# A change to a kernel

A Trainium2 kernel in raw Bass. Each change is traced through the code before it is run; then its result is given, and at the end why.

## The inputs

The reference program's inputs, by name, type and shape:

~~~text
L0_attn_x: float32 [2, 1024, 128]
L0_attn_Wq: float32 [128, 128]
L0_attn_Wk: float32 [128, 128]
L0_attn_Wv: float32 [128, 128]
L0_attn_Wo: float32 [128, 128]
L0_attn_W_down_kv: float32 [128, 32]
L0_attn_W_up_k: float32 [32, 128]
L0_attn_W_up_v: float32 [32, 128]
L0_ffn_router_w: float32 [160, 128]
L0_ffn_expert_bias: float32 [160]
L0_ffn_w_gate: float32 [160, 64, 128]
L0_ffn_w_down: float32 [160, 128, 64]
L0_ffn_w_gate_shared: float32 [64, 128]
L0_ffn_w_down_shared: float32 [128, 64]
L1_attn_M_init: float32 [128, 128]
L1_attn_eta_w: float32 [128]
L1_attn_eta_b: float32 [1]
L1_attn_alpha_w: float32 [128]
L1_attn_alpha_b: float32 [1]
L1_attn_gate_w: float32 [128]
L1_attn_gate_b: float32 [1]
L1_attn_vg_w1: float32 [128, 128]
L1_attn_vg_w2: float32 [128, 128]
L1_ffn_gate_w: float32 [8, 128]
L1_ffn_w13_weight: float32 [8, 512, 128]
L1_ffn_w2_weight: float32 [8, 128, 256]
~~~

## The kernel

This version passes the check below. Parts that the changes do not touch are left out, as marked.

~~~python
from contextlib import ExitStack
import concourse.bass as bass
import numpy as np
from concourse import mybir
F32 = mybir.dt.float32
BF16 = mybir.dt.bfloat16
F32R = mybir.dt.float32r
I32 = mybir.dt.int32
ALU = mybir.AluOpType
ACT = mybir.ActivationFunctionType
AX = mybir.AxisListType
P = 128
B, S, D = 2, 1024, 128
T = B * S
NT = T // P
G = 4
GW = T // G
TPG = NT // G
H, HD = 16, 8
NH = B * H
QT = S // P
# ... lines 22 to 27 left out
NE, EI, TOPK = 160, 64, 8
MT_N = NE * EI // P
ROUTED = 2.5
CB = 4
# ... lines 32 to 38 left out
RING = 8
# ... lines 40 to 42 left out
class Link:
    def __init__(self, eng, sem):
        self.eng, self.sem, self.n, self.turn = eng, sem, 0, 0
    def sign(self, ins):
        ins.then_inc(self.sem, 1)
        self.n += 1
        return ins
    def wait(self):
        self.eng.wait_ge(self.sem, self.n + self.turn)
# ... lines 52 to 57 left out
def build(nc, a, out):
    with ExitStack() as ctx:
        def sb(name, shape, dt=F32):
            return ctx.enter_context(nc.sbuf_tensor(name, shape, dt))
        def sem(name):
            return ctx.enter_context(nc.semaphore(name))
# ... lines 64 to 70 left out
        def bank(n):
            return wide[n // 2][:, (n % 2) * 512:(n % 2) * 512 + 512]
        x = sb("x", [P, NT, D])
        xn = sb("xn", [P, NT, D])
        xnT = sb("xnT", [P, T])
# ... lines 76 to 78 left out
        ident = sb("ident", [P, P])
        half = sb("half", [P, NT])
# ... lines 81 to 100 left out
        k_stack = [[sb(f"k_stack{s}{u}", [P, S], BF16) for u in range(2)] for s in range(2)]
        v_cur = [sb(f"v_cur{u}", [P, QT, 32]) for u in range(2)]
        ring = sb("ring", [P, RING * S])
# ... lines 104 to 121 left out
        evac = [sb(f"evac{u}", [P, GW]) for u in range(2)]
        o_sum = [sb(f"o_sum{u}", [P, QT // 2, 2, HD + 1]) for u in range(2)]
        o_inv = sb("o_inv", [P, 2, QT])
        sc = [ring[:, u * S:(u + 1) * S] for u in range(2)]
        pr = [ring[:, (2 + u) * S:(3 + u) * S] for u in range(2)]
        prT = [ring[:, (4 + u) * S:(5 + u) * S] for u in range(2)]
        row = sb("row", [P, 2, 4])
        oT = big[:, 0:T]
        w_router = sb("w_router", [P, NE])
        b_router = sb("b_router", [P, NE])
# ... lines 132 to 140 stand in the diff
        cb = [ring[:, u * T:(u + 1) * T] for u in range(CB)]
        xh = sb("xh", [P, T], F32R)
        xl = sb("xl", [P, T], F32R)
        raw_pairs = (3, 2)
        w_raw = [big[:, 3 * S:3 * S + 6 * D], big[:, 3 * S + 6 * D:3 * S + 13 * D]]
        w_parts = sb("w_parts", [P, CB * 6 * D], F32R)
        staged = [xh, xl]
# ... lines 148 to 151 left out
        def up_parts(u):
            return [w_parts[:, u * 4 * D + k * D:u * 4 * D + (k + 1) * D] for k in range(2)]
        def down_parts(u):
            return [w_parts[:, u * 4 * D + (2 + k) * D:u * 4 * D + (3 + k) * D] for k in range(2)]
# ... lines 156 to 161 stand in the diff
        accT = big[:, 0:T]
        w_tok = sb("w_tok", [P, 3])
        b_tok = sb("b_tok", [P, 3])
        m0 = sb("m0", [P, D])
# ... lines 166 to 168 left out
        ones = sb("ones", [P, P])
        root = sb("root", [P, NT])
        state = [sb(f"state{b}", [P, 2 * D]) for b in range(B)]
        kept = [ring[:, 7 * S + b * 2 * D:7 * S + (b + 1) * 2 * D] for b in range(B)]
# ... lines 173 to 208 left out
        c_dram = dram("c_rows", [NE, T], F32)
# ... lines 210 to 223 left out
        xnT_ready = sem("xnT_ready")
# ... lines 225 to 251 left out
        first_half = sem("first_half")
        whole = sem("whole")
        corner_done = sem("corner_done")
        exp_done = sem("exp_done")
        pv_done = sem("pv_done")
        v_loaded = sem("v_loaded")
        evac_ready = sem("evac_ready")
# ... lines 259 to 272 stand in the diff
        y_psum = sem("y_psum")
        x_ready = sem("x_ready")
        w3_loaded = sem("w3_loaded")
        logit2_psum = sem("logit2_psum")
# ... lines 277 to 284 left out
        w_saved = [sem(f"w_saved{u}") for u in range(2)]
# ... lines 286 to 321 left out
        norm_psum = sem("norm_psum")
        norm_sq = sem("norm_sq")
        norm_ready = sem("norm_ready")
        mem_psum = sem("mem_psum")
# ... lines 326 to 340 stand in the diff
        hl_ready = sem("hl_ready")
        moe_zero = sem("moe_zero")
        raw_loaded = [sem(f"raw_loaded{u}") for u in range(2)]
        parts_loaded = [sem(f"parts_loaded{u}") for u in range(CB)]
# ... lines 345 to 363 left out
        def logits1(g):
            return wide[2 + g % 2][:].rearrange("p (b e) -> p b e", b=2)[:, :, 0:2 * NE]
        block = ctx.enter_context(nc.Block())
        @block.sync
        def _(sp):
            for g in range(G):
                ts = slice(g * TPG, (g + 1) * TPG)
                sp.dma_start(x[:, ts, :], x_dram(a["x"])[:, ts, :]).then_inc(x_loaded, 16)
# ... lines 372 to 374 left out
            for dst, src in ((w_router[:], a["w_router"]), (w_shared[:], a["w_shared"]), (wd_shared[:], a["wd_shared"]),
                             (b_router[:], bass.AP(a["b_router"].tensor, 0, [[0, P], [1, NE]]))):
                sp.dma_start(dst, src).then_inc(w1_loaded, 16)
            sp.dma_start(b_pair[:], bass.AP(a["b_tok"].tensor, 0, [[1, 2], [1, 1]])).then_inc(w2_loaded, 16)
            sp.dma_start(b_tok[:], bass.AP(a["b_tok"].tensor, 0, [[0, P], [1, 3]])).then_inc(w2_loaded, 16)
# ... lines 380 to 383 left out
            def load_raw(i, u):
                n, w = raw_pairs[u], a["w_exp"]
                sp.dma_start(w_raw[u][:, 0:n * 2 * D].rearrange("p (m n) -> p m n", m=n),
                             w[bass.ds(i * 5 + 3 * u, n), :, :].rearrange("m p n -> p m n")).then_inc(raw_loaded[u], 16)
# ... lines 388 to 390 left out
            def save_parts(i, u):
                n = raw_pairs[u]
                sp.wait_ge(w_split, i * 2 + (u + 1))
                sp.dma_start(w_dram[bass.ds(i * 5 + 3 * u, n), :, :].rearrange("m p n -> p m n"),
                             staged[u][:, 0:n * 4 * D].bitcast(F32).rearrange("p (m n) -> p m n", m=n)).then_inc(w_saved[u], 16)
                if u == 1:
                    sp.dma_start(w2_dram[bass.ds(i, 1), :, :].rearrange("m p n -> p (m n)"), xl[:, 8 * D:14 * D].bitcast(F32))\
                        .then_inc(w_saved[1], 16)
            for u in range(2):
                load_raw(0, u)
            def load_stacks(n, u):
                for v in range(2):
# ... lines 403 to 405 left out
                    for i in range(3):
                        sp.dma_start(k_stack[v][u][i * 3 * HD:(i + 1) * 3 * HD, :],
                                     bass.AP(k_dram[v].tensor, n * (3 * HD * S), [[S, 3 * HD], [1, S]])).then_inc(stacks_loaded[u], 16)
# ... lines 409 to 454 left out
            with sp.Else():
# ... lines 456 to 458 left out
                with sp.Fori(0, NH // 2 - 1) as i:
                    next_heads(i, s_psum)
            for u in range(2):
                save_parts(NH // 2 - 1, u)
            def load_pair(m, u):
                sp.dma_start(w_parts[:, u * 4 * D:u * 4 * D + 2 * D].bitcast(F32), w_dram[bass.ds(m, 1), :, 0:2 * D].rearrange("m p n -> p (m n)"))\
                    .then_inc(parts_loaded[u], 16)
                sp.dma_start(w_parts[:, u * 4 * D + 2 * D:(u + 1) * 4 * D].bitcast(F32),
                             bass.AP(w_dram.tensor, m * (P * 4 * D) + 2 * D, [[4 * D, EI], [EI * 4 * D, 2], [1, 2 * D]]))\
                    .then_inc(parts_loaded[u], 16)
# ... lines 469 to 476 stand in the diff
                        .then_inc(cb_loaded[2 * u + h], 16)
            sp.wait_ge(w_saved[0], 16 + NH // 2 * 16)
            sp.wait_ge(w_saved[1], 16 + NH // 2 * 32)
            for u in range(CB):
# ... lines 481 to 497 stand in the diff
            for u in range(CB):
                load_ffn(u, u)
            sp.wait_ge(c2T_ready, 2)
            sp.dma_start(c2_dram, c2T).then_inc(c_saved, 16)
            sp.wait_ge(c_saved, (2 * G + 1) * 16)
# ... lines 503 to 512 left out
            for g in range(G):
                ts = slice(g * TPG, (g + 1) * TPG)
                sp.wait_ge(x_ready, G * 3 + g + 1)
                sp.dma_start(x_dram(out)[:, ts, :], x[:, ts, :]).then_inc(stored, 16)
            sp.wait_ge(stored, 16 * G)
        @block.gpsimd
        def _(pool):
# ... lines 520 to 538 left out
            def norm(k):
                for g in range(G):
                    ts = slice(g * TPG, (g + 1) * TPG)
                    pool.wait_ge(var_ready, G * k + g + 1)
                    link(pool.tensor_scalar(rstd[:, ts], mv[:, ts, 1], EPS, None, ALU.add))
                    pool.tensor_tensor(rstd[:, ts], rstd[:, ts], half[:, ts], ALU.pow).then_inc(rstd_ready, 1)
            norm(0)
            def late_part(k):
                g, s_ = 2 + k // 4, k % 4
                part, cols = late_parts[k], slice(g % 2 * GW, (g % 2 + 1) * GW)
# ... lines 549 to 554 left out
                pool.tensor_tensor(part[:, 2, :], late_f, part[:, 1, :], ALU.subtract).then_inc(late_ready, 1)
# ... lines 556 to 631 left out
            pool.sem_inc(moe_zero, 1)
# ... lines 633 to 636 left out
            link.wait()
# ... lines 638 to 647 left out
            link.wait()
            pool.sem_inc(ffn_zero, 1)
            norm(2)
            for h in range(2):
                ts = slice(h * NT // 2, (h + 1) * NT // 2)
                link(pool.tensor_tensor(inv_norm[:, ts], mv[:, ts, 1], rstd[:, ts], ALU.mult))
                link(pool.tensor_tensor(inv_norm[:, ts], inv_norm[:, ts], rstd[:, ts], ALU.mult))
                link(pool.tensor_scalar(inv_norm[:, ts], inv_norm[:, ts], float(D), NORM_EPS * NORM_EPS, ALU.mult, ALU.max))
                pool.tensor_tensor(inv_norm[:, ts], inv_norm[:, ts], half[:, ts], ALU.pow).then_inc(root_ready, 1)
# ... lines 657 to 659 left out
            norm(3)
        @block.scalar
        def _(act):
            link = Link(act, act_link)
            act.wait_ge(table, 1)
            link(act.activation(fold[:, 0, :], time, ACT.Exp, scale=-DECAY))
            act.activation(fold[:, 1, :], time, ACT.Exp, scale=DECAY).then_inc(folds_ready, 1)
            act.wait_ge(table, 2)
# ... lines 668 to 687 stand in the diff
            for n, (to, from_) in enumerate(((w_T, bank(7)[:, 0:P]), (a_T, bank(7)[0:LAT, P:2 * P]), (a_up, bank(7)[:, 2 * P:4 * P]))):
                act.wait_ge(w_up_psum, n + 1)
                act.activation(to, from_, ACT.Copy).then_inc(w_up_ready, 1)
            def take_xnT(g):
                act.wait_ge(xnT_psum, g + 1)
                act.activation(xnT[:, g * GW:(g + 1) * GW], bank(g % 2), ACT.Copy).then_inc(xnT_ready, 1)
            def take_qk(g):
                act.wait_ge(q_psum, g + 1)
                act.activation(qk_f[g][:, 0, :], bank(2 + g % 2), ACT.Copy, scale=SCALE).then_inc(q_ready, 1)
                act.wait_ge(k_psum, g + 1)
                act.activation(qk_f[g][:, 1, :], bank(4 + g % 2), ACT.Copy).then_inc(k_ready, 1)
            def take_v(g):
                act.wait_ge(v_psum, g + 1)
                b, t0 = g // 2, (g % 2) * TPG
# ... lines 702 to 705 left out
            def cast_q(g, i):
                act.wait_ge(q_folded, q_folds[g][i])
                act.activation(parts[g][:, 0:2, i, :], folded_q[g], ACT.Copy).then_inc(q_cast, 1)
            def cast_k(g, i):
                act.wait_ge(k_folded, 3 * g + i + 1)
                act.activation(parts[g][:, 2:4, i, :], folded_k[g], ACT.Copy).then_inc(k_cast, 1)
# ... lines 712 to 740 left out
            with act.If(fast == 1):
                act.sem_inc(exp_done, CREDIT)
                with act.Fori(0, NH // 2) as i:
                    for c in range(2 * QT):
# ... lines 745 to 748 left out
                        act.activation(ring[:, c % RING * S:(c % RING + 1) * S], wide[c % 2][:], ACT.Exp,
                                       bias=minus_bound[:]).then_inc(exp_done, 1)
            with act.Else():
# ... lines 752 to 754 left out
                act.activation(decay[:], decay[:], ACT.Exp, scale=-DECAY).then_inc(table, 1)
                act.activation(unfold[:], distance, ACT.Exp, scale=-DECAY).then_inc(table, 1)
                act.sem_inc(exp_ready, CREDIT)
                act.sem_inc(prT_ready, CREDIT)
                with act.Fori(0, NH // 2) as i:
                    for c in range(2 * QT + 1):
                        if c < 2 * QT:
                            n = i * (2 * QT) + c
                            ready(act, max_ready, n)
                            free(act, prT_psum, n)
                            free(act, o_ready, n)
                            act.activation(pr[c % 2], sc[c % 2], ACT.Exp, bias=row[:, c % 2, 1:2],
                                           accum_out=row[:, c % 2, 2:3]).then_inc(exp_ready, 1)
                        if c >= 1:
                            n = i * (2 * QT) + (c - 1)
                            ready(act, prT_psum, n)
                            free(act, o_psum, n)
                            act.activation(prT[(c - 1) % 2], wide[2][:], ACT.Copy).then_inc(prT_ready, 1)
# ... lines 773 to 795 stand in the diff
                ready(act, weighted, n - 1)
                act.wait_ge(done, n + CREDIT)
                act.activation(hh[(c - 1) % 2][:], hidden, ACT.Copy).then_inc(split, 1)
            with act.Fori(0, MT_N // 2) as i:
                for c in range(2 * G):
                    n = i * (2 * G) + c
                    ready(act, z_psum, n)
                    act.activation(bank(4 + c % ZB), bank(4 + c % ZB), ACT.Silu).then_inc(silu_ready, 1)
                    high_part(n, c, bank(4 + (c - 1) % ZB), hid_ready, down_done, hh_ready)
            high_part(MT_N * G, 0, bank(4 + ZB - 1), hid_ready, down_done, hh_ready)
            for g in range(G):
                act.wait_ge(acc_done, 1)
                act.activation(accT[:, g * GW:(g + 1) * GW], bank(g), ACT.Copy).then_inc(accT_ready, 1)
            act.wait_ge(fold_psum, 1)
            link(act.activation(vg2_cat[:, 0:D], vg2T[:], ACT.Copy, scale=1.0 / CH))
# ... lines 811 to 817 stand in the diff
            act.activation(by_chunk[:, 0, :], bank(4)[:, 0:B * NCH], ACT.Sigmoid, bias=b_tok[:, 2:3]).then_inc(gate_row, 1)
            act.wait_ge(steps_ready, 1)
            for b in range(B):
                act.activation(kept[b], state[b][:], ACT.Copy, scale=steps[:, 0, b, 0:1]).then_inc(side_ready, 1)
            for n in range(NCH):
                act.wait_ge(scale_ready, n + 1)
                for b in range(B):
                    act.wait_ge(mz_psum[b], n + 1)
                    act.activation(silu_z[b][:], bank(b)[:, 0:CH], ACT.Silu, scale=m_norm[:, 3, b:b + 1],
# ... lines 827 to 829 left out
                    act.activation(m_sq[:, 0, :], state[0][:, 0:D], ACT.Square, accum_out=m_norm[:, 0, 0:1]).then_inc(side_ready, 1)
                for b in range(B):
                    act.wait_ge(out_psum[b], n + 1)
                    act.activation(out_sum[b][:], bank(4 + b)[:, CH:2 * CH], ACT.Copy).then_inc(side_ready, 1)
# ... lines 834 to 842 stand in the diff
            act.sem_inc(hh2_ready, CREDIT - 1)
            with act.Fori(0, NE2) as i:
                for c in range(2 * G):
                    n = i * (2 * G) + c
                    ready(act, gate_z, n)
                    free(act, gated_ready, n)
                    act.activation(act_out[c % 2], bank(4 + 2 * (c % 2)), ACT.Silu).then_inc(silu2_ready, 1)
                    high_part(n, c, hid[(c - 1) % 2], hid2_ready, down2_done, hh2_ready)
            high_part(FT_N * G, 0, hid[1], hid2_ready, down2_done, hh2_ready)
            for g in range(G):
                act.wait_ge(acc2_done, 1)
                act.activation(accT[:, g * GW:(g + 1) * GW], bank(g), ACT.Copy).then_inc(accT2_ready, 1)
        @block.tensor
        def _(pe):
            pe.wait_ge(consts, 1)
            def norm(k, read_group=None):
                for g in range(G):
                    n = G * k + g
                    pe.wait_ge(xn_ready, n + 1)
                    if g >= 2:
                        pe.wait_ge(xnT_ready, n - 1)
                    for t in range(TPG):
                        ins = pe.transpose(bank(n % 2)[:, t * P:(t + 1) * P], xn[:, g * TPG + t, :], ident[:])
                    ins.then_inc(xnT_psum, 1)
                    if read_group and g:
                        read_group(g - 1)
                if read_group:
                    read_group(G - 1)
# ... lines 871 to 875 left out
            pe.matmul(bank(7)[:, 0:P], wv[:], ident[:], start=False, stop=True).then_inc(w_up_psum, 1)
# ... lines 877 to 887 left out
            def products_of(g):
                cols = xnT[:, g * GW:(g + 1) * GW]
                pe.wait_ge(xnT_ready, g + 1)
# ... lines 891 to 895 left out
                pe.matmul(bank(2 + g % 2), wq[:], cols, start=True, stop=True).then_inc(q_psum, 1)
                pe.matmul(bank(4 + g % 2), a_up[:, 0:D], cols, start=True, stop=True).then_inc(k_psum, 1)
# ... lines 898 to 921 left out
            with pe.If(fast == 1):
# ... lines 923 to 955 left out
                def turn(n, u, half_):
# ... lines 957 to 961 left out
                    if half_ == 1:
                        ins.then_inc(evacT_psum, 1)
# ... lines 964 to 978 left out
            with pe.Else():
                pe.sem_inc(s_psum, CREDIT)
                pe.sem_inc(prT_psum, CREDIT)
                pe.sem_inc(o_psum, CREDIT)
                with pe.Fori(0, NH // 2) as i:
                    for c in range(2 * QT + 2):
                        if c < 2 * QT:
# ... lines 986 to 992 left out
                            ins.then_inc(s_psum, 1)
                        if 1 <= c < 2 * QT + 1:
# ... lines 995 to 999 left out
                            ins.then_inc(prT_psum, 1)
                        if c >= 2:
# ... lines 1002 to 1009 left out
                            ins.then_inc(o_psum, 1)
            pe.wait_ge(o_all, 1)
            for g in range(G):
                b, q0 = g // 2, (g % 2) * TPG
                if g >= 2:
                    pe.wait_ge(oT_ready, g - 1)
                for t in range(TPG):
                    ins = pe.transpose(bank(g % 2)[:, t * P:(t + 1) * P],
                                       o_heads[:, q0 + t, 1 + b * H:1 + (b + 1) * H, :].rearrange("p n d -> p (n d)"), ident[:])
                ins.then_inc(oT_psum, 1)
            for g in range(G):
                pe.wait_ge(oT_ready, g + 1)
                if g >= 2:
                    pe.wait_ge(x_ready, g - 1)
                for t in range(TPG):
# ... lines 1025 to 1064 stand in the diff
            pe.wait_ge(xl_ready, G)
            for opened in (z_psum, down_done, low_used):
                pe.sem_inc(opened, CREDIT)
            def three(out_, w, x_, stop, start=True):
                for k, (i, j) in enumerate(((0, 0), (1, 0), (0, 1))):
                    ins = pe.matmul(out_, w[i], x_[j], start=start and k == 0, stop=stop and k == 2,
                                    skip_group_check=not start)
                return ins
            def down_low(done_step, w, n, ready_low, opened=CREDIT):
                pe.wait_ge(ready_low, n + (2 + opened))
                return pe.matmul(bank(done_step % G), w[0], hl[done_step % 2][:], start=False, stop=False, skip_group_check=True)
            def down_high(done_step, w, n, ready_high):
                ready(pe, ready_high, n)
                for part in w:
                    ins = pe.matmul(bank(done_step % G), part, hh[done_step % 2][:], start=False, stop=False, skip_group_check=True)
# ... lines 1080 to 1082 left out
            pe.wait_ge(parts_loaded[CB - 1], 32)
            turn_ = CB * G
            with pe.Fori(0, MT_N // CB) as i:
                for c in range(turn_):
                    n, u, g = i * turn_ + c, c // G, c % G
                    cols = slice(g * GW, (g + 1) * GW)
# ... lines 1089 to 1091 left out
                    three(bank(4 + c % ZB), up_parts(u), (xh[:, cols], xl[:, cols]), True).then_inc(z_psum, 1)
# ... lines 1093 to 1113 left out
            def token_scalars(g):
                if g < G - 1:
                    spare(7, 2)
                pe.wait_ge(xnT_ready, 2 * G + g + 1)
                if g >= 2:
                    pe.wait_ge(tok_ready, g - 1)
                pe.matmul(bank(2 + g % 2)[0:2, :], w_tok[:, 0:2], xnT[:, g * GW:(g + 1) * GW], start=True, stop=True).then_inc(tok_psum, 1)
# ... lines 1121 to 1129 left out
            pe.transpose(bank(5)[:, 0:2 * C2], half_rows, ident[0:2 * C2, 0:2 * C2]).then_inc(km_psum, 1)
# ... lines 1131 to 1187 left out
            pe.wait_ge(parts_loaded[CB - 1], loaded2 + 16)
# ... lines 1189 to 1192 left out
            with pe.Fori(0, FT_N // CB) as i:
                for c in range(turn_):
                    n, u, g = i * turn_ + c, c // G, c % G
                    cols = slice(g * GW, (g + 1) * GW)
# ... lines 1197 to 1199 left out
                    three(bank(4 + 2 * (c % 2)), ffn_parts(u, 0), (xh[:, cols], xl[:, cols]), True).then_inc(gate_z, 1)
# ... lines 1201 to 1203 left out
                    three(bank(5 + 2 * (c % 2)), ffn_parts(u, 1), (xh[:, cols], xl[:, cols]), True).then_inc(up_z, 1)
# ... lines 1205 to 1215 left out
        def _(dve):
            link = Link(dve, dve_link)
            def norm(k):
                for g in range(G + 1):
                    if g < G:
                        tiles = range(g * TPG, (g + 1) * TPG)
                        if k == 0:
                            dve.wait_ge(x_loaded, 16 * G)
                        else:
                            dve.wait_ge(x_ready, G * (k - 1) + g + 1)
                        for t in tiles:
                            link.sign(dve.bn_stats(stats[:, t, :], x[:, t, :]))
                        link.wait()
                        for t in tiles:
                            ins = dve.bn_aggr(mv[:, t, :], stats[:, t, :])
                            if t < tiles[-1]:
                                link.sign(ins)
                        link.wait()
                        ins.then_inc(var_ready, 1)
                    if g >= 1:
                        tiles = range((g - 1) * TPG, g * TPG)
                        dve.wait_ge(rstd_ready, G * k + g)
                        for t in tiles:
                            ins = dve.tensor_scalar(xn[:, t, :], x[:, t, :], mv[:, t, 0:1], rstd[:, t:t + 1], ALU.subtract, ALU.mult)
                            if t < tiles[-1]:
# ... lines 1241 to 1252 stand in the diff
            for u in range(2):
                for v in range(2):
                    for stack in (q_stack, k_stack):
                        ins = dve.memset(stack[v][u][:], 0.0)
                        if (u, v, stack) != (1, 1, k_stack):
                            link.sign(ins)
            link.wait()
            ins.then_inc(stacks_zero, 1)
            norm(0)
            def twice(ap):
                return bass.AP(ap.tensor, ap.offset, [list(ap.ap[0]), [0, 2], [1, GW]])
            def fold_q(g):
# ... lines 1265 to 1267 left out
                dve.tensor_tensor(folded_q[g], twice(qk_f[g][:, 0, :]), fold[:, :, g * GW:(g + 1) * GW], ALU.mult).then_inc(q_folded, 1)
            def fold_k(g):
                dve.wait_ge(k_ready, g + 1)
                dve.tensor_tensor(folded_k[g], twice(qk_f[g][:, 1, :]), fold[:, :, g * GW:(g + 1) * GW], ALU.mult).then_inc(k_folded, 1)
            def rest_q(g, i):
                dve.wait_ge(q_cast, 2 * g + i + 1)
                to = folded_q[g] if i == 0 else parts[g][:, 0:2, 2, :]
                dve.tensor_tensor(to, folded_q[g], parts[g][:, 0:2, i, :], ALU.subtract).then_inc(q_folded, 1)
            def rest_k(g, i):
                dve.wait_ge(k_cast, 2 * g + i + 1)
                to = folded_k[g] if i == 0 else parts[g][:, 2:4, 2, :]
                dve.tensor_tensor(to, folded_k[g], parts[g][:, 2:4, i, :], ALU.subtract).then_inc(k_folded, 1)
# ... lines 1280 to 1302 left out
            dve.scalar_tensor_tensor(bound[0:1, 0:1], bound[0:1, 5:6], 0.0, bound[0:1, 6:7], ALU.mult, ALU.add).then_inc(bound_sq, 1)
# ... lines 1304 to 1313 left out
            with dve.If(fast == 1):
                flink = Link(dve, heads_link)
                dve.sem_inc(corner_done, CREDIT)
                dve.sem_inc(evac_ready, CREDIT)
                dve.sem_inc(head_ready, CREDIT)
# ... lines 1319 to 1329 left out
                def finish(n, u, part):
# ... lines 1331 to 1335 left out
                    elif part == 1:
                        flink.wait()
                        flink.sign(dve.reciprocal(o_inv[:, u, :].rearrange("p (t h) -> p t h", t=4), o_sum[u][:, :, :, HD]))
                    else:
                        flink.wait()
                        for h in range(2):
                            inv = o_inv[:, u, h:QT:2]
# ... lines 1343 to 1348 left out
                        flink.wait()
                        ins.then_inc(head_ready, 1)
# ... lines 1351 to 1371 left out
            with dve.Else():
                dve.wait_ge(table, 6)
                slink = Link(dve, heads_link)
                dve.sem_inc(s_clamped, CREDIT)
                dve.sem_inc(max_ready, CREDIT)
                dve.sem_inc(o_ready, CREDIT)
                with dve.Fori(0, NH // 2) as i:
                    per_turn = 2 * QT * 4
                    slink.turn = i * per_turn
                    for c in range(2 * QT + 2):
                        if c < 2 * QT:
# ... lines 1383 to 1386 left out
                            dve.tensor_tensor(sc[c % 2], wide[c % 2][:], unfold[:, at:at + S], ALU.mult).then_inc(s_clamped, 1)
# ... lines 1388 to 1391 left out
                            dve.tensor_scalar(row[:, c % 2, 1:2], row[:, c % 2, 0:1], -1.0, None, ALU.mult).then_inc(max_ready, 1)
                        if c >= 2:
                            n, u, q = i * (2 * QT) + (c - 2), (c - 2) // QT, (c - 2) % QT
                            ready(dve, exp_ready, n)
                            slink(dve.reciprocal(row[:, c % 2, 3:4], row[:, c % 2, 2:3]))
                            ready(dve, o_psum, n)
                            o_tile = o_heads[:, q, :, :].rearrange("p n d -> p (n d)")
                            dve.tensor_scalar(o_tile[:, bass.ds((i * 2 + (u + 1)) * HD, HD)], bank(6 + c % 2)[:, 0:HD],
                                              row[:, c % 2, 3:4], None, ALU.mult).then_inc(o_ready, 1)
                    assert slink.n == per_turn
                ready(dve, o_ready, NH * QT - 1)
                dve.sem_inc(o_all, 1)
            for g in range(G):
                ts = slice(g * TPG, (g + 1) * TPG)
                dve.wait_ge(y_psum, g + 1)
# ... lines 1407 to 1418 stand in the diff
                dve.wait_ge(gate_ready, g + 1)
# ... lines 1420 to 1438 stand in the diff
            def low_part(n, c, hidden, high_ready, done, split):
                ready(dve, high_ready, n - 1)
                dve.wait_ge(done, n + (1 + CREDIT))
                dve.tensor_tensor(hl[(c - 1) % 2][:], hidden, hh[(c - 1) % 2][:].bitcast(F32), ALU.subtract).then_inc(split, 1)
# ... lines 1443 to 1450 stand in the diff
            low_part(MT_N * G, 0, bank(4 + ZB - 1), hh_ready, low_used, hl_ready)
            for g in range(G):
                ts = slice(g * TPG, (g + 1) * TPG)
                dve.wait_ge(acc_psum, g + 1)
                dve.tensor_tensor(x[:, ts, :], x[:, ts, :], bank(4 + g).rearrange("p (t d) -> p t d", t=TPG), ALU.add)\
                    .then_inc(x_ready, 1)
            norm(2)
            def inverse_norms(h):
                ts = slice(h * NT // 2, (h + 1) * NT // 2)
# ... lines 1460 to 1467 left out
                link.wait()
                ins.then_inc(by_half_ready, 1)
            def chunk_sums(g):
                dve.wait_ge(tok_ready, g + 1)
                dve.tensor_reduce(tok_sum[:, g * GW // CH:(g + 1) * GW // CH],
                                  tok_rows[:, g * GW:(g + 1) * GW].rearrange("p (c t) -> p c t", t=CH), AX.X, ALU.add).then_inc(tok_sums, 1)
# ... lines 1474 to 1494 left out
            def take_out(n):
                for b in range(B):
                    dve.wait_ge(side_ready, B + 5 * n + (2 if n < NCH - 1 else 1) + b)
                    dve.scalar_tensor_tensor(memT[:, b * S + n * CH:b * S + (n + 1) * CH], bank(4 + b)[:, 0:CH], m_norm[:, 3, b:b + 1],
                                             out_sum[b][:], ALU.mult, ALU.add).then_inc(out_taken[b], 1)
            for n in range(NCH):
# ... lines 1501 to 1517 left out
                link.wait()
                dve.wait_ge(scale_ready, n + 1)
                if n < NCH - 1:
                    for b in range(B):
                        link.sign(dve.tensor_scalar(kept[b], kept[b], m_norm[:, 3, b:b + 1], None, ALU.mult))
                    link.wait()
                    for b in range(B):
                        dve.wait_ge(err_psum[b], n + 1)
                        dve.scalar_tensor_tensor(state[b][:], bank(6 + b)[:, 0:2 * D], steps[:, n, b, 1:2],
                                                 kept[b], ALU.mult, ALU.add).then_inc(state_ready[b], 1)
                    dve.wait_ge(state_ready[1], n + 1)
                    dve.tensor_tensor_reduce(m_sq[:, 1, :], state[1][:, 0:D], state[1][:, 0:D], 1.0, 0.0,
                                             ALU.mult, ALU.add, m_norm[:, 0, 1:2]).then_inc(rows_ready, 1)
            take_out(NCH - 1)
            for g in range(G):
                ts = slice(g * TPG, (g + 1) * TPG)
                dve.wait_ge(mem_psum, g + 1)
                dve.tensor_tensor(x[:, ts, :], x[:, ts, :], bank(g).rearrange("p (t d) -> p t d", t=TPG), ALU.add)\
                    .then_inc(x_ready, 1)
# ... lines 1537 to 1542 left out
            dve.tensor_tensor(soft[:], logits, by_row(r_max[:], NE2), ALU.subtract).then_inc(shifted, 1)
# ... lines 1544 to 1550 left out
            def mark_two(k):
                for t in range(NT):
                    link.sign(dve.max(best[:, k, t, :], padded[:, k, t, :]))
                link.wait()
                link(dve.tensor_copy(taken[:, k, :, 0:2], best[:, k, :, 0:2]))
                for t in range(NT):
                    link.sign(dve.match_replace(marked[:, k, t, :], taken[:, k, t, :], padded[:, k, t, :], -2.0))
                link.wait()
            mark_two(0)
            link(dve.tensor_scalar(marked[:, 0, :, :], marked[:, 0, :, :], -2.0, None, ALU.is_equal))
            for k in range(2):
                link.sign(dve.tensor_tensor(padded[:, 1, :, k:8:2], soft[:, :, k:8:2], marked[:, 0, :, 0:4], ALU.mult))
            link.wait()
            mark_two(1)
            link(dve.tensor_scalar(marked[:, 1, :, :], marked[:, 1, :, :], -2.0, None, ALU.is_equal))
            link(dve.tensor_tensor(combine2[:], padded[:, 1, :, 0:8], marked[:, 1, :, 0:8], ALU.mult))
# ... lines 1567 to 1572 stand in the diff
            dve.sem_inc(hid2_ready, CREDIT)
            dve.sem_inc(hl2_ready, CREDIT)
            with dve.Fori(0, NE2 // 2) as i:
                for c in range(4 * G):
                    n, u, g = i * (4 * G) + c, c // (2 * G), c % G
# ... lines 1578 to 1580 left out
                    dve.tensor_tensor(gated[c % 2], act_out[c % 2], bank(5 + 2 * (c % 2)), ALU.mult).then_inc(gated_ready, 1)
                    ready(dve, gated_ready, n)
                    if c % (2 * G) in (0, 2):
                        dve.wait_ge(cb_loaded[2 * u + c % (2 * G) // 2], i * 16 + (MT_N // CB * 16 + 16))
                    free(dve, hh2_ready, n)
                    dve.wait_ge(hl2_ready, n + CREDIT)
                    dve.tensor_tensor(hid[c % 2], gated[c % 2], cb[u][:, g * GW:(g + 1) * GW], ALU.mult).then_inc(hid2_ready, 1)
                    low_part(n, c, hid[(c - 1) % 2], hh2_ready, low2_used, hl2_ready)
            low_part(FT_N * G, 0, hid[1], hh2_ready, low2_used, hl2_ready)
            for g in range(G):
                ts = slice(g * TPG, (g + 1) * TPG)
                dve.wait_ge(acc2_psum, g + 1)
                dve.tensor_tensor(x[:, ts, :], x[:, ts, :], bank(4 + g).rearrange("p (t d) -> p t d", t=TPG), ALU.add)\
                    .then_inc(x_ready, 1)
# ... lines 1595 to 1620 left out
~~~

## The check

Each version is built for the chip and then run in the instruction-level simulator with its race detector on. The run must end, and the outputs must be finite and agree with the reference within bounds. A version can fail by a data race, a semaphore race, a deadlock, NaN or inf, wrong values, a read of memory that it has not written, or a refusal by the build. The simulator fills memory that was never written with NaN and refuses most reads of bytes that still belong to an earlier tile.

## Change 1, to the kernel above

~~~diff
--- before.py
+++ after.py
@@ -132,9 +132,10 @@
         w_shared = sb("w_shared", [P, EI])
         wd_shared = sb("wd_shared", [EI, D])
         gates = big[:, 2 * T:2 * T + NT * NE].rearrange("p (t e) -> p t e", t=NT)
-        rest = [ring[:, (5 + u) * S:(5 + u) * S + TPG * NE].rearrange("p (t e) -> p t e", t=TPG) for u in range(2)]
+        rest = [ring[:, (2 * g + 1) * S:(2 * g + 1) * S + TPG * NE].rearrange("p (t e) -> p t e", t=TPG) for g in range(G)]
         top = sb("top", [P, NT, 8])
         top_sum = sb("top_sum", [P, NT])
+        early_table = sb("early_table", [P, 1])
         top_inv = sb("top_inv", [P, NT])
         cT_first = xn[:, :, :].rearrange("p t d -> p (t d)")
         cT_last = fold[0:NE - P, :, :].rearrange("p a b -> p (a b)")
@@ -156,6 +157,7 @@
         def ffn_parts(u, j):
             return [w_parts[:, u * 6 * D + (3 * k + j) * D:u * 6 * D + (3 * k + j + 1) * D] for k in range(2)]
         act_out = [q_stack[0][u][:].bitcast(F32) for u in range(2)]
+        shared_hid = act_out + [k_stack[0][u][:].bitcast(F32) for u in range(2)]
         hid = [q_stack[1][u][:].bitcast(F32) for u in range(2)]
         hh = [sb(f"hh{u}", [P, GW], F32R) for u in range(2)]
         hl = [sb(f"hl{u}", [P, GW], F32R) for u in range(2)]
@@ -259,14 +261,14 @@
         evacT_psum = sem("evacT_psum")
         head_ready = sem("head_ready")
         heads_link = sem("heads_link")
-        s_psum = sem("s_psum")
-        s_clamped = sem("s_clamped")
-        max_ready = sem("max_ready")
-        exp_ready = sem("exp_ready")
-        prT_psum = sem("prT_psum")
+        s_psum = whole
+        s_clamped = corner_done
+        max_ready = evac_ready
+        exp_ready = exp_done
+        prT_psum = evacT_psum
         prT_ready = sem("prT_ready")
         o_psum = sem("o_psum")
-        o_ready = sem("o_ready")
+        o_ready = head_ready
         o_all = sem("o_all")
         oT_psum = sem("oT_psum")
         oT_ready = sem("oT_ready")
@@ -326,15 +328,16 @@
         w1_loaded = sem("w1_loaded")
         shared_psum = sem("shared_psum")
         shared_act = sem("shared_act")
-        shared_down = sem("shared_down")
         logit_psum = sem("logit_psum")
-        logit_ready = sem("logit_ready")
+        xh_ready = sem("xh_ready")
+        scaled_ready = sem("scaled_ready")
         gate_ready = sem("gate_ready")
         combine_ready = sem("combine_ready")
         xl_ready = sem("xl_ready")
         cT_psum = sem("cT_psum")
         cT_ready = sem("cT_ready")
         c_saved = sem("c_saved")
+        cb_early = [sem(f"cb_early{u}") for u in range(CB)]
         cb_loaded = [sem(f"cb_loaded{u}") for u in range(CB)]
         w_split = sem("w_split")
         hh_ready = sem("hh_ready")
@@ -469,8 +472,9 @@
             def load_ffn(m, u):
                 sp.dma_start(w_parts[:, u * 6 * D:(u + 1) * 6 * D].bitcast(F32), w2_dram[bass.ds(m, 1), :, :].rearrange("m p n -> p (m n)"))\
                     .then_inc(parts_loaded[u], 16)
-            def load_rows(m, u):
-                sp.dma_start(cb[u], bass.AP(c_dram.tensor, m * (2 * T), [[0, EI], [T, 2], [1, T]])).then_inc(cb_loaded[u], 16)
+            def load_rows(m, u, h):
+                sp.dma_start(cb[u][:, h * S:(h + 1) * S], bass.AP(c_dram.tensor, m * (2 * T) + h * S, [[0, EI], [T, 2], [1, S]]))\
+                    .then_inc((cb_early, cb_loaded)[h][u], 16)
             def load_rows2(e, u):
                 for h in range(2):
                     sp.dma_start(cb[u][:, h * S:(h + 1) * S], bass.AP(c2_dram.tensor, e * T + h * S, [[0, P], [1, S]]))\
@@ -481,17 +485,18 @@
                 load_pair(u, u)
             for g in range(G):
                 cols = slice(g * GW, (g + 1) * GW)
-                sp.wait_ge(cT_ready, 2 * g + 1)
+                sp.wait_ge(cT_ready, 2 * g + 2)
                 sp.dma_start(c_dram[0:P, cols], cT_first[:, cols]).then_inc(c_saved, 16)
-                sp.wait_ge(cT_ready, 2 * g + 2)
                 sp.dma_start(c_dram[P:NE, cols], cT_last[:, cols]).then_inc(c_saved, 16)
-            sp.wait_ge(c_saved, 2 * G * 16)
-            for u in range(CB):
-                load_rows(u, u)
+                if g % 2:
+                    sp.wait_ge(c_saved, 2 * (g + 1) * 16)
+                    for u in range(CB):
+                        load_rows(u, u, g // 2)
             with sp.Fori(0, MT_N // CB - 1) as i:
                 for u in range(CB):
                     sp.wait_ge(hid_ready, i * (CB * G) + ((u + 1) * G + CREDIT))
-                    load_rows(i * CB + (CB + u), u)
+                    for h in range(2):
+                        load_rows(i * CB + (CB + u), u, h)
                     sp.wait_ge(low_used, i * (CB * G) + ((u + 1) * G + 3 + CREDIT))
                     load_pair(i * CB + (CB + u), u)
             sp.wait_ge(acc_done, 1)
@@ -668,20 +673,17 @@
             link(act.activation(near, diagonal, ACT.Abs))
             link(act.activation(corner[:], near, ACT.Exp, scale=-DECAY))
             act.activation(ratio, diagonal, ACT.Exp, scale=-DECAY).then_inc(folds_ready, 1)
-            def norm(k):
+            def norm(k, follow):
                 for g in range(G):
                     n = G * k + g
                     act.wait_ge(xnT_psum, n + 1)
                     cols = slice(g * GW, (g + 1) * GW)
-                    if k == 1 and g == 0:
-                        act.wait_ge(w_saved[0], 16 + NH // 2 * 16)
-                    if k % 2:
-                        act.activation(xh[:, cols], bank(n % 2), ACT.Copy)
                     act.activation(xnT[:, cols], bank(n % 2), ACT.Copy).then_inc(xnT_ready, 1)
-                    if k == 2 and g:
-                        token_gates(g - 1)
-                if k == 2:
-                    token_gates(G - 1)
+                    if g:
+                        follow(g - 1)
+            def high_x(g):
+                cols = slice(g * GW, (g + 1) * GW)
+                act.activation(xh[:, cols], xnT[:, cols], ACT.Copy).then_inc(xh_ready, 1)
             def token_gates(g):
                 act.wait_ge(tok_psum, g + 1)
                 act.activation(tok_rows[:, g * GW:(g + 1) * GW], bank(2 + g % 2)[0:2, :], ACT.Sigmoid, bias=b_pair[:]).then_inc(tok_ready, 1)
@@ -773,23 +775,34 @@
             for g in range(G):
                 act.wait_ge(oT_psum, g + 1)
                 act.activation(oT[:, g * GW:(g + 1) * GW], bank(g % 2), ACT.Copy).then_inc(oT_ready, 1)
-            norm(1)
-            for g in range(G):
-                ts = slice(g * TPG, (g + 1) * TPG)
-                act.wait_ge(logit_ready, g + 1)
-                act.activation(gates[:, ts, :], gates[:, ts, :], ACT.Sigmoid).then_inc(gate_ready, 1)
+            act.activation(early_table[:], half[:, 0:1], ACT.Sigmoid)
+            def take_logits(g):
+                act.wait_ge(logit_psum, g + 1)
+                act.activation(gates[:, g * TPG:(g + 1) * TPG, :].rearrange("p (b t) e -> p b t e", b=2),
+                               logits1(g).rearrange("p b (t e) -> p b t e", t=2), ACT.Sigmoid).then_inc(gate_ready, 1)
+            norm(1, take_logits)
+            take_logits(G - 1)
+            act.wait_ge(w_saved[0], 16 + NH // 2 * 16)
+            for g in range(G):
+                high_x(g)
+            act.wait_ge(moe_zero, 1)
             for g in range(G):
                 act.wait_ge(shared_psum, g + 1)
-                if g >= 2:
-                    act.wait_ge(shared_down, g - 1)
-                if g < 2:
-                    act.wait_ge(moe_zero, 1)
-                act.activation(act_out[g % 2][0:EI], bank(4 + g % 2)[0:EI, :], ACT.Silu).then_inc(shared_act, 1)
-            for g in range(G):
+                act.activation(shared_hid[g][0:EI], bank(2 + g % 2)[0:EI, :], ACT.Silu).then_inc(shared_act, 1)
+            def take_cT(g):
                 cols = slice(g * GW, (g + 1) * GW)
                 act.wait_ge(cT_psum, g + 1)
                 act.activation(cT_first[:, cols], bank(4 + g % 2), ACT.Copy).then_inc(cT_ready, 1)
-                act.activation(cT_last[:, cols], bank(6 + g % 2)[0:NE - P, :], ACT.Copy).then_inc(cT_ready, 1)
+                if g < G - 1:
+                    act.activation(cT_last[:, cols], bank(6 + g % 2)[0:NE - P, :], ACT.Copy).then_inc(cT_ready, 1)
+            for g in range(G):
+                act.wait_ge(combine_ready, g + 1)
+                for t in range(TPG):
+                    act.activation(rest[g][:, t, :], rest[g][:, t, :], ACT.Copy, scale=top_inv[:, g * TPG + t:g * TPG + t + 1])\
+                        .then_inc(scaled_ready, 1)
+                if g:
+                    take_cT(g - 1)
+            take_cT(G - 1)
             act.sem_inc(silu_ready, CREDIT)
             act.sem_inc(hh_ready, CREDIT - 1)
             def high_part(n, c, hidden, weighted, done, split):
@@ -811,7 +824,8 @@
             act.activation(vg2_cat[:, D:2 * D], bank(2)[:, 0:D], ACT.Copy, scale=1.0 / CH).then_inc(fold_ready, 1)
             for b in range(B):
                 act.activation(state[b][:, D:2 * D], bank(2)[:, D:2 * D], ACT.Copy).then_inc(fold_ready, 1)
-            norm(2)
+            norm(2, token_gates)
+            token_gates(G - 1)
             act.wait_ge(rows_psum, 1)
             act.activation(half_rows, bank(4)[0:2 * B * NCH, 0:D], ACT.Copy).then_inc(km_ready, 1)
             act.wait_ge(gate_psum, 1)
@@ -834,9 +848,10 @@
                 for b in range(B if n < NCH - 1 else 0):
                     act.wait_ge(state_ready[b], n + 1)
                     act.activation(kept[b], state[b][:], ACT.Copy, scale=steps[:, n + 1, b, 0:1]).then_inc(side_ready, 1)
-            norm(3)
+            norm(3, high_x)
             act.wait_ge(shifted, 1)
             act.activation(soft[:], soft[:], ACT.Exp).then_inc(exp2_ready, 1)
+            high_x(G - 1)
             act.wait_ge(c2T_psum, 1)
             act.activation(c2T[:, 0:S], wide[2][0:NE2, :], ACT.Copy).then_inc(c2T_ready, 1)
             act.sem_inc(silu2_ready, CREDIT)
@@ -1025,40 +1040,43 @@
                     ins = pe.matmul(bank(2 + g % 2)[:, t * P:(t + 1) * P], oT[:, g * GW + t * P:g * GW + (t + 1) * P], wo[:],
                                     start=True, stop=True)
                 ins.then_inc(y_psum, 1)
-            def shared_sum(g):
-                pe.wait_ge(shared_act, g + 1)
-                pe.matmul(bank(g), wd_shared[:], act_out[g % 2][0:EI], start=True, stop=False, skip_group_check=True)\
-                    .then_inc(shared_down, 1)
             pe.wait_ge(w1_loaded, 4 * 16)
+            def router_biases(g):
+                row_ = b_router[0:1, :]
+                for b in range(2):
+                    pe.matmul(logits1(g)[:, b, :], ones[0:1, :], bass.AP(row_.tensor, row_.offset, [list(row_.ap[0]), [0, 2], [1, NE]]),
+                              start=True, stop=False, skip_group_check=True)
             def router_logits(g):
                 pe.wait_ge(xnT_ready, G + g + 1)
-                if g >= 2:
-                    pe.wait_ge(logit_ready, g - 1)
                 for t in range(TPG):
                     ins = pe.matmul(logits1(g)[:, t // 2, t % 2 * NE:(t % 2 + 1) * NE], xnT[:, (g * TPG + t) * P:(g * TPG + t + 1) * P],
-                                    w_router[:], start=True, stop=True)
+                                    w_router[:], start=False, stop=True, skip_group_check=True)
                 ins.then_inc(logit_psum, 1)
+                if g < G - 2:
+                    pe.wait_ge(gate_ready, g + 1)
+                    router_biases(g + 2)
+            for g in range(2):
+                router_biases(g)
             norm(1, router_logits)
             for g in range(G):
+                if g == 0:
+                    pe.wait_ge(x_ready, G)
                 if g >= 2:
                     pe.wait_ge(shared_act, g - 1)
+                pe.matmul(bank(2 + g % 2)[0:EI, :], w_shared[:], xnT[:, g * GW:(g + 1) * GW], start=True, stop=True)\
+                    .then_inc(shared_psum, 1)
+            pe.wait_ge(shared_act, G)
+            for g in range(G):
+                pe.matmul(bank(g), wd_shared[:], shared_hid[g][0:EI], start=True, stop=False, skip_group_check=True)
+            for g in range(G):
                 if g == 0:
-                    pe.wait_ge(logit_ready, G)
-                pe.matmul(bank(4 + g % 2)[0:EI, :], w_shared[:], xnT[:, g * GW:(g + 1) * GW], start=True, stop=True)\
-                    .then_inc(shared_psum, 1)
-                if g:
-                    shared_sum(g - 1)
-            shared_sum(G - 1)
-            for g in range(G):
-                pe.wait_ge(combine_ready, g + 1)
-                if g == 0:
-                    pe.wait_ge(shared_act, G)
-                    pe.wait_ge(logit_ready, G)
+                    pe.wait_ge(gate_ready, G)
                 if g >= 2:
                     pe.wait_ge(cT_ready, 2 * (g - 1))
                 for t in range(TPG):
-                    pe.transpose(bank(4 + g % 2)[:, t * P:(t + 1) * P], rest[g % 2][:, t, 0:P], ident[:])
-                    ins = pe.transpose(bank(6 + g % 2)[0:NE - P, t * P:(t + 1) * P], rest[g % 2][:, t, P:NE], ident[:])
+                    pe.wait_ge(scaled_ready, g * TPG + t + 1)
+                    pe.transpose(bank(4 + g % 2)[:, t * P:(t + 1) * P], rest[g][:, t, 0:P], ident[:])
+                    ins = pe.transpose(bank(6 + g % 2)[0:NE - P, t * P:(t + 1) * P], rest[g][:, t, P:NE], ident[:])
                 ins.then_inc(cT_psum, 1)
             pe.wait_ge(moe_zero, 1)
             pe.wait_ge(cT_ready, 2 * G)
@@ -1241,12 +1259,9 @@
                                 link.sign(ins)
                         link.wait()
                         ins.then_inc(xn_ready, 1)
-                if k % 2:
-                    for g in range(G):
-                        low_x(k, g)
             def low_x(k, g):
                 cols = slice(g * GW, (g + 1) * GW)
-                dve.wait_ge(xnT_ready, G * k + g + 1)
+                dve.wait_ge(xh_ready, k // 2 * G + g + 1)
                 if k == 1 and g == 0:
                     dve.wait_ge(w_saved[1], 16 + NH // 2 * 32)
                 dve.tensor_tensor(xl[:, cols], xnT[:, cols], xh[:, cols].bitcast(F32), ALU.subtract).then_inc(xl_ready, 1)
@@ -1407,12 +1422,6 @@
                 dve.tensor_tensor(x[:, ts, :], x[:, ts, :], bank(2 + g % 2).rearrange("p (t d) -> p t d", t=TPG), ALU.add)\
                     .then_inc(x_ready, 1)
             norm(1)
-            dve.wait_ge(w1_loaded, 4 * 16)
-            bias4 = bass.AP(b_router[:].tensor, b_router[:].offset, [list(b_router[:].ap[0]), [0, 2], [0, 2], [1, NE]])
-            for g in range(G):
-                dve.wait_ge(logit_psum, g + 1)
-                v = gates[:, g * TPG:(g + 1) * TPG, :].rearrange("p (b t) e -> p b t e", b=2)
-                dve.tensor_tensor(v, logits1(g).rearrange("p b (t e) -> p b t e", t=2), bias4, ALU.add).then_inc(logit_ready, 1)
             for g in range(G):
                 tiles = range(g * TPG, (g + 1) * TPG)
                 ts = slice(g * TPG, (g + 1) * TPG)
@@ -1420,19 +1429,18 @@
                 for t in tiles:
                     link.sign(dve.max(top[:, t, :], gates[:, t, :]))
                 link.wait()
-                if g >= 2:
-                    dve.wait_ge(cT_psum, g - 1)
-                left = rest[g % 2]
+                left = rest[g]
                 for t in tiles:
                     link.sign(dve.match_replace(left[:, t % TPG, :], top[:, t, :], gates[:, t, :], -1.0))
                 link(dve.tensor_reduce(top_sum[:, ts], top[:, ts, :], AX.X, ALU.add))
-                link(dve.tensor_scalar(top_sum[:, ts], top_sum[:, ts], 1e-9, None, ALU.add))
-                link(dve.reciprocal(top_inv[:, ts], top_sum[:, ts]))
-                link(dve.tensor_scalar(top_inv[:, ts], top_inv[:, ts], -ROUTED, None, ALU.mult))
-                link(dve.scalar_tensor_tensor(left[:, :, :], left[:, :, :], 0.0, gates[:, ts, :], ALU.max, ALU.subtract))
-                inv = top_inv[:, ts]
-                dve.tensor_tensor(left[:, :, :], left[:, :, :],
-                                  bass.AP(inv.tensor, inv.offset, [list(inv.ap[0]), list(inv.ap[1]), [0, NE]]), ALU.mult).then_inc(combine_ready, 1)
+                link(dve.tensor_scalar(top_sum[:, ts], top_sum[:, ts], 1e-9, -1.0 / ROUTED, ALU.add, ALU.mult))
+                link.sign(dve.reciprocal(top_inv[:, ts], top_sum[:, ts]))
+                link.wait()
+                dve.scalar_tensor_tensor(left[:, :, :], left[:, :, :], 0.0, gates[:, ts, :], ALU.max, ALU.subtract).then_inc(combine_ready, 1)
+            for g in range(G):
+                low_x(1, g)
+            dve.wait_ge(cT_psum, G)
+            dve.tensor_copy(cT_last[:, (G - 1) * GW:G * GW], bank(6 + (G - 1) % 2)[0:NE - P, :]).then_inc(cT_ready, 1)
             dve.wait_ge(cT_ready, 2 * G)
             dve.memset(bank(4 + ZB - 1), 0.0).then_inc(hid_ready, CREDIT)
             dve.sem_inc(hl_ready, CREDIT + 1)
@@ -1443,8 +1451,8 @@
             with dve.Fori(0, MT_N // CB) as i:
                 for c in range(CB * G):
                     n, u, g = i * (CB * G) + c, c // G, c % G
-                    if g == 0:
-                        dve.wait_ge(cb_loaded[u], i * 16 + 16)
+                    if g % 2 == 0:
+                        dve.wait_ge((cb_early, cb_loaded)[g // 2][u], i * 16 + 16)
                     ready(dve, silu_ready, n)
                     dve.tensor_tensor(bank(4 + c % ZB), bank(4 + c % ZB), cb[u][:, g * GW:(g + 1) * GW], ALU.mult).then_inc(hid_ready, 1)
                     low_part(n, c, bank(4 + (c - 1) % ZB), hh_ready, low_used, hl_ready)
@@ -1567,6 +1575,8 @@
             link(dve.tensor_reduce(r_sum[:], best[:, 1, :, 0:2], AX.X, ALU.add))
             link(dve.reciprocal(r_sum[:], r_sum[:]))
             dve.tensor_tensor(combine2[:], combine2[:], by_row(r_sum[:], NE2), ALU.mult).then_inc(combine2_ready, 1)
+            for g in range(G):
+                low_x(3, g)
             dve.wait_ge(c2T_psum, 1)
             dve.tensor_copy(c2T[:, S:2 * S], wide[3][0:NE2, :]).then_inc(c2T_ready, 1)
             dve.sem_inc(gated_ready, CREDIT)
~~~

### Trace

1. Hunks in order.
 - `rest`: four slices of `ring` at S, 3S, 5S and 7S. New `early_table` [P,1].
 - `shared_hid`: `act_out` plus `k_stack[0][u]`.
 - Slow-path semaphores become aliases of fast-path ones. `shared_down` and `logit_ready` go; `xh_ready`, `scaled_ready` and `cb_early` arrive.
 - `load_rows` is split by halves. SP waits `cT_ready` at 2g+2 and loads half rows after g=1 and g=3.
 - Scalar: `norm(k, follow)`, `high_x`, Sigmoid straight from PSUM into `gates`, shared Silu from banks 2/3, per-tile scaling of `rest`, `take_cT`.
 - Tensor: router bias by matmul into banks 4 to 7, shared sums, transposes gated by `scaled_ready`.
 - Vector: bias add removed, `low_x` moved, normalisation shortened, last `cT_last` copy taken over, `cb_early` waits, `low_x(3, g)` added.

2. Aliased semaphores. Could both users run? `s_psum = whole`, `exp_ready = exp_done` and the rest are used by the fast side under `If(fast == 1)` and by the slow side under `Else`. The six targets are distinct names, and the printed credits (`exp_done`, `corner_done`, `evac_ready`, `head_ready`) sit inside one branch each. No printed line after the branches waits on them. Closed on the printed lines.

3. `rest` against `cb`. `cb[u]` covers 2uS to 2uS+2S, and `rest[g]` starts at (2g+1)S with 4*160 = 640 columns, below S = 1024. So `rest[g]` lies in the upper half of `cb[g]`. The early load h=0 writes only lower halves. The h=1 load follows `c_saved` 128, which follows `cT_ready` 8, which follows `cT_psum` 4, so every transpose has read `rest`. Closed.

4. Row counts. MT_N = 80, so each of `cb_early[u]` and `cb_loaded[u]` gets 20 loads of 16. Vector waits `i*16 + 16`, from 16 to 320. The later phase starts at `MT_N // CB * 16 + 16` = 336. The source AP 64*2*1024 fits [128, S]. Closed.

5. Router bias. `router_biases(g)` writes 320 columns in each of two banks with `start=True`, and the logits use `start=False`. The PSUM page of the Trainium skill says that bits set by a matmul make the next one without `first_mm` add; both 160-column parts are covered. Reuse: PE waits `gate_ready` g+1 before `router_biases(g + 2)`. Trip g=1 on PE: transpose group 1, logits 0, wait `gate_ready` 1; Scalar copies groups 0 and 1, then runs `take_logits(0)`. No cycle. The initialisation of `ones` is in lines left out.

6. `gates` occupies `big` 4096 to 6656 and `w_raw[1]` 3840 to 4736. The old writer came after `low_x`, hence after the `w_saved[1]` wait; Scalar now writes before its `w_saved` wait. Whether another chain orders the last read of `w_raw[1]` rests on the splitting lines, which are left out. Open.

7. Shared expert. Banks 2/3 are freed by `pe.wait_ge(x_ready, G)`, and each reuse waits `shared_act` g-1. The down products go to banks 0 to 3 after `shared_act` G. A k_stack bitcast gives 512 columns = GW. Closed.

8. Normalisation: reciprocal of (sum+1e-9)*(-1/ROUTED) is the old -ROUTED/(sum+1e-9). `top_inv` is waited through `link.wait()` before `combine_ready`, and Scalar multiplies by a [P,1] scale, which the engine takes. Values agree.

9. `cT_ready`: whose increments can reach each threshold? Scalar gives two for g = 0, 1, 2 and one for g = 3. Vector gives one: `dve.tensor_copy(cT_last[:, (G - 1) * GW:G * GW], ...).then_inc(cT_ready, 1)`. The total is 8, so waits for `2 * G` need everything. PE waits 2 at g=2 and 4 at g=3. SP waits 2, 4, 6, 8.

10. Is Vector's increment ordered after Scalar's fifth and sixth? Vector waits `dve.wait_ge(cT_psum, G)`. The fourth `cT_psum` needs `scaled_ready` 16 and `cT_ready` 4. In Scalar's order the scaling of group 3 precedes `take_cT(2)`: the loop at g=3 scales four tiles, then calls `take_cT(g - 1)`. So PE may finish group 3 while Scalar has `take_cT(2)` still to run. Vector's `low_x(1, g)` waits `xh_ready` and `w_saved[1]`, both earlier than this on Scalar's side. Nothing makes Vector wait for `take_cT(2)`.

11. Consequence: `cT_ready` can stand at 4, Scalar's `cT_first` copy for group 2 makes 5, and Vector's copy for group 3 makes 6. SP at g=2 passes `sp.wait_ge(cT_ready, 2 * g + 2)` and stores `cT_last[:, cols]` for columns 1024 to 1535, which Scalar may not have written. Step 9's total is right but the threshold 6 does not name its increments. This is a semaphore race.

12. PE banks: could the Vector copy itself collide? It reads bank 7 after `cT_psum` 4, while Scalar's `take_cT(2)` reads banks 4 and 6 and `take_cT(3)` reads bank 5. Disjoint. PE waits `cT_ready` 8 before what follows. Closed.

13. `high_x` reads `xnT` written by the same engine. For k=1, `take_logits(G - 1)` has waited `logit_psum` 4, which follows `xnT_ready` of all groups. For k=3, `high_x(0)` follows the copies of groups 0 and 1; the only wait is `xnT_psum` of group 1, and PE needs no `xnT_ready` of this norm for g<2. So no printed semaphore covers Scalar's own write before its read. The language rules say same-engine waits are often required; whether one intervening instruction suffices on ScalarE, the Trainium skill does not say. This is a possible data race, and much later than step 11.

14. `xh_ready` thresholds: k=1 uses 1 to 4, k=3 uses 5 to 8, and `high_x(G - 1)` is issued before the `c2T` copy. `early_table` reads `half`, which GpSimd already used in `norm(0)`. Both close.

15. The threshold 6 in step 11 can be met by different sets of increments, with no ordering line between Vector's copy and Scalar's `take_cT(2)`. It comes earlier than step 13 and rests wholly on printed lines. Step 6 stays open on unseen lines. The forecast is a semaphore race on `cT_ready`, with a data race as the second candidate.

Verdict before the run: it fails with a semaphore race (chance of passing: 9 in 100).

### Result

The version failed with a semaphore race.

~~~text
SemaphoreRace: SP (I-573) waits for semaphore $226 cT_ready >= 6, which can be met by Activation (I-1875) (incremented it to 5), Activation (I-1876) (incremented it to 6) and also by Activation (I-1875) (incremented it to 5), Activation (I-1876) (incremented it to 6), Activation (I-1878) (incremented it to 8): on hardware the wait may pass after either.
~~~

## Trying a fix

Steps 10 and 11 found it: I-1875 and I-1876 are `take_cT(2)`, I-1878 is group 3's Scalar copy, and I-573 is SP's wait for 6. Vector's copy must wait for 6. Step 13's unguarded `high_x` reads in `norm(3)` are mended too.

~~~diff
--- before.py
+++ after.py
@@ -681,4 +681,6 @@
                     act.activation(xnT[:, cols], bank(n % 2), ACT.Copy).then_inc(xnT_ready, 1)
                     if g:
+                        if k == 3:
+                            act.wait_ge(xnT_ready, n)
                         follow(g - 1)
             def high_x(g):
@@ -1441,4 +1443,5 @@
                 low_x(1, g)
             dve.wait_ge(cT_psum, G)
+            dve.wait_ge(cT_ready, 2 * (G - 1))
             dve.tensor_copy(cT_last[:, (G - 1) * GW:G * GW], bank(6 + (G - 1) % 2)[0:NE - P, :]).then_inc(cT_ready, 1)
             dve.wait_ge(cT_ready, 2 * G)
~~~

Scalar alone can supply the first six increments, and Vector's comes after them, so 6 names groups 0 to 2 and 8 names all. Scalar needs nothing from Vector's copy, so no cycle arises. In `norm(3)`, `xnT_ready` at n covers group g - 1 before `high_x` reads it. The remaining risk is a fault in later phases or left-out lines. Chance of passing: 82 in 100.

The patched version passed the check.

The run confirms that the patched version has no race the check sees; it was not run on a chip. The wait for 6 cures the fault and gives up only the overlap of Vector's copy with `take_cT(2)`. "Vector's copy must wait for 6" is too strong: a semaphore of its own would also do. No run tested the `xnT_ready` hunk alone, and it leaves `high_x(G - 1)` to the `shifted` wait. The Vector instruction that raises `shifted` is printed, but the lines just before it, which would tie it to Scalar's last `xnT` copy, are left out.

## Why change 1 failed

The deciding rule comes from the message: a wait for a count may not be satisfiable by different sets of increments. An increment that the wait does not count is safe when it is ordered after the wait, or after the increments that the wait counts. Vector's was ordered after neither. The message lists only Scalar's increments; that the loose one is Vector's follows from the code, and the run with Vector's added wait bears it out. Before the change Scalar made all eight increments in program order, so each threshold named its own copies.

By the code a chip could be harmed: with 4, the `cT_first` copy of group 2 and Vector's copy, the count is 6, and SP may store `cT_last` columns 1024 to 1535 before they are written. Not run on a chip.

The trace in hindsight. The forecast was right. Steps 9 to 11 decided it, and they hold but for one remark in step 10: the total of 8 is correct, but the threshold 6 is not tied to Scalar's sixth increment. Step 10's remark that `w_saved[1]` comes earlier on Scalar's side is not supported, since the stores that SP issues raise it and Scalar waits only for `w_saved[0]` there. The conclusion stands, because that wait does not order Vector after `take_cT(2)` either.

Step 13's doubt, Scalar's own `xnT` write before `high_x` reads it, is not settled by the message. The patched version adds `act.wait_ge(xnT_ready, n)` in `norm(3)`, which covers groups 0 to 2; whether the version without that line would race there was not run.

Step 6 rested on left-out lines and stayed open. The patched version leaves that order as it was and the checker accepted it; the lines that would settle it by reading are not printed. Steps 2 and 5 also leaned on left-out lines.

To carry over. When the last of several increments of a counting semaphore moves to another engine, check every intermediate threshold, not just the total: the new signer is safe when, for each earlier threshold, it is ordered after the increments that the threshold counts or after the wait for it, or when it has its own semaphore.
